# A change to a kernel

A Trainium2 kernel in raw Bass. Each change is traced through the code before it is run; then its result is given, and at the end why.

## The inputs

From the reference program:

~~~python
kernel_name = 'mk_adj_ffn_d1_adj_r2_c822c0'
~~~

The reference program's inputs, by name, type and shape:

~~~text
x: float32 [128, 128, 128]
adj: float32 [128, 128, 128]
L0_gnn_W_rel: float32 [128, 128]
L0_gnn_b_rel: float32 [128]
L0_gnn_W_root: float32 [128, 128]
L0_gnn_ln_gamma: float32 [128]
L0_gnn_ln_beta: float32 [128]
L0_ffn_Wg: float32 [128, 8]
L0_ffn_bg: float32 [8]
L0_ffn_W1: float32 [8, 128, 256]
L0_ffn_b1: float32 [8, 256]
L0_ffn_W2: float32 [8, 256, 128]
L0_ffn_b2: float32 [8, 128]
~~~

## The kernel

This version passes the check below. Parts that the changes do not touch are left out, as marked.

~~~python
from contextlib import ExitStack
import numpy as np
import concourse.bass as bass
from concourse import mybir
F32 = mybir.dt.float32
BF16 = mybir.dt.bfloat16
U32 = mybir.dt.uint32
I32 = mybir.dt.int32
ALU = mybir.AluOpType
ACT = mybir.ActivationFunctionType
AX = mybir.AxisListType
P = 128
GRAPHS = 128
TOKENS = GRAPHS * P
UB = 4
UNITS = GRAPHS // UB
A_DEEP = 8
A_LOOPS = UNITS // A_DEEP
LOADS = 4
DEEP = 4
E = 8
HID = 256
HT = HID // P
EPS = 1e-5
PAIRS = [(a, b) for a in range(E) for b in range(a + 1, E)]
NG = len(PAIRS)
C = 256
CJ = C // P
REGION = C + TOKENS
CHUNKS = (TOKENS - NG) // C + NG
CHUNKS += -CHUNKS % DEEP
CQUADS = CHUNKS // DEEP
ROW = 132
ID, MEAN, RSTD = P, P + 1, P + 2
PACK = HID + HT * P + HT
BIG = 1e38
T_IDENT = 0
T_TRI = T_IDENT + P
T_W = T_TRI + P
T_CODE = T_W + E
T_BASE = T_CODE + NG
T_VALS = T_BASE + NG
T_CHUNK = T_VALS + 4 * NG
T_COLS = T_CHUNK + 1
def constants():
    t = np.zeros((P, T_COLS), np.float32)
    t[:, T_IDENT:T_IDENT + P] = np.eye(P)
    t[:, T_TRI:T_TRI + P] = np.triu(np.ones((P, P)), 1)
    t[:, T_W:T_W + E] = E - np.arange(E)
    t[:, T_CODE:T_CODE + NG] = [(E - a) * E + (E - b) for a, b in PAIRS]
    t[:, T_BASE:T_BASE + NG] = [g * REGION + C for g in range(NG)]
    t[:, T_VALS + NG:T_VALS + 2 * NG] = [a for a, b in PAIRS]
    t[:, T_VALS + 2 * NG:T_VALS + 3 * NG] = [b for a, b in PAIRS]
    t[:, T_VALS + 3 * NG:T_VALS + 4 * NG] = np.arange(NG)
    t[:, T_CHUNK] = np.arange(P)
    ids = (np.arange(P)[:, None] + P * np.arange(GRAPHS)[None, :]).astype(np.uint32)
    pad = np.zeros((P, CJ * ROW), np.uint32)
    pad[:, ID::ROW] = TOKENS
    return t, ids, pad
def back(k, q, d, deep):
    return (k, q - d) if q >= d else (k - 1, q - d + deep)
def exists(k, q, d, deep, n):
    return not isinstance(k, int) or 0 <= deep * k + q - d < n
def unit(k, q, d=0):
    return exists(k, q, d, A_DEEP, UNITS)
def slot(k, q, d=0):
    return exists(k, q, d, A_DEEP, UNITS + 2)
def chunk(k, q, d=0):
    return exists(k, q, d, DEEP, CHUNKS)
def build(nc, x, adj, W_rel, b_rel, W_root, gamma, beta, Wg, bg, W1, b1, W2, b2, table, ids, pad, out):
    rows_dram = nc.dram_tensor("rows_by_group", [NG * REGION, ROW], F32, kind="Internal").ap()
    with ExitStack() as ctx:
        def sb(name, shape, dt=F32):
            return ctx.enter_context(nc.sbuf_tensor(name, shape, dt))
        def sem(name):
            return ctx.enter_context(nc.semaphore(name))
        def sems(name, n):
            return [sem(f"{name}{i}") for i in range(n)]
        tab = sb("tab", [P, T_COLS])
        ident = tab[:, T_IDENT:T_IDENT + P]
        tok_ids = sb("tok_ids", [P, GRAPHS], U32)
        pad_rows = sb("pad_rows", [P, CJ * ROW], U32)
        tri = sb("tri", [P, P], BF16)
        tri_rest = sb("tri_rest", [P, P], BF16)
        ones = sb("ones", [P, P], BF16)
        ones_row = sb("ones_row", [1, P])
        base_row = sb("base_row", [1, 2 * UB, NG])
        w_in = sb("w_in", [P, 2, P])
        w_gam = sb("w_gam", [P, 2, P])
        w_cen = sb("w_cen", [P, 2, P])
        center = sb("center", [P, P])
        gam = sb("gam", [P, 1])
        bet = sb("bet", [P, 1])
        bet_mat = sb("bet_mat", [P, P])
        brel_b = sb("brel_b", [P, P])
        const_b = sb("const_b", [P, 2, P])
        wg_in = sb("wg_in", [P, E])
        wg = sb("wg", [P, E])
        bgb = sb("bgb", [P, E])
        experts = sb("experts", [P, E, PACK])
        b2b = sb("b2b", [P, E, P])
        b2_pair = sb("b2_pair", [P, NG, P])
# ... lines 103 to 108 left out
        rstd = sb("rstd", [P, 2, 3, UB])
        xr_scale = sb("xr_scale", [P, 2, UB])
        xr_bias = sb("xr_bias", [P, 2, UB])
        xT = sb("xT", [P, 2, UB, P])
        aT = sb("aT", [P, 2, UB, P])
        pr = sb("pr", [P, 2, UB, 2, P])
        xr = sb("xr", [P, 2, UB, P])
        row = sb("row", [P, A_DEEP, UB, ROW])
        row_u = row[:, :, :, :].bitcast(U32)
        x1T = sb("x1T", [P, 2, UB, P])
        PB = 2 * UB
# ... lines 120 to 142 left out
        in_end = sb("in_end", [P, NG])
        in_g = sb("in_g", [P, NG])
        at = sb("at", [P, NG])
        last_at = sb("last_at", [P, NG])
        near = sb("near", [P, NG])
        picked = sb("picked", [P, 4, NG])
        chunk_cols = sb("chunk_cols", [P, 4], I32)
        chunk_tab = sb("chunk_tab", [1, CHUNKS * 4], I32)
        rows = sb("rows", [P, DEEP, CJ, ROW])
        rows_u = rows[:, :, :, :].bitcast(U32)
        out_ids = sb("out_ids", [P, DEEP, CJ], U32)
        wbuf = sb("wbuf", [P, DEEP, 2, PACK])
        xs = sb("xs", [P, 2, CJ, P])
        xsT = sb("xsT", [P, 2, C])
        xb = sb("xb", [P, DEEP, CJ, P])
        gT = sb("gT", [P, 2, 2, HT, C])
        ob = sb("ob", [P, DEEP, CJ, P])
        bank = [ctx.enter_context(nc.psum_tensor(f"bank{i}", [P, 512], F32)) for i in range(8)]
        def four(b):
            return b[:, :].rearrange("p (b c) -> p b c", b=UB)
        ps_a, ps_x, ps_c, ps_x1 = four(bank[0]), four(bank[1]), four(bank[2]), four(bank[3])
        ps_pr = [bank[4 + i][:, :].rearrange("p (b w c) -> p b w c", b=2, w=2) for i in range(2)]
        ps_g = bank[6][:, 0:PB * E].rearrange("p (b e) -> p b e", b=PB)
        ps_r = bank[7][:, 0:PB * NG].rearrange("p (b g) -> p b g", b=PB)
        ps_w = bank[4][:, 0:2 * P].rearrange("p (w c) -> p w c", w=2)
        ps_cb = bank[5][:, 0:2 * P].rearrange("p (w c) -> p w c", w=2)
        ps_wg = bank[6][:, 0:E]
        ps_xs = [bank[0][:, 0:C], bank[7][:, 0:C]]
# ... lines 171 to 174 left out
        s_exp = sem("experts_in")
        s_pad = sem("padding_rows_out")
        s_ready = sem("constants_built")
        s_setup = sem("setup_step")
# ... lines 179 to 184 left out
        s_psxT = sem("xT_in_psum")
        s_xT = sem("xT_ready")
        s_pspr = sem("products_in_psum")
        s_pr = sem("products_ready")
        s_conv = sem("conv_in_psum")
        s_bn = sem("bn_step")
        s_var = sem("variances_ready")
        s_std = sem("stds_ready")
        s_rstd = sem("rstds_ready")
# ... lines 194 to 208 left out
        s_scat = sems("rows_scattered", A_DEEP)
        s_tb = sem("chunk_table_step")
        s_tbd = sem("chunk_table_ready")
        s_tbm = sem("chunk_table_in_row")
        s_rows = sems("rows_in", DEEP)
        s_w = sem("weights_copied")
        s_xs = sem("chunk_normed")
        s_xb = sem("rows_used")
        s_psxs = sem("chunk_xT_in_psum")
        s_xsT = sem("chunk_xT_ready")
        s_h = sem("hidden_in_psum")
        s_gel = sem("gelu_ready")
        s_y = sem("y_in_psum")
        s_ob = sem("out_rows_ready")
        s_out = sems("out_rows_scattered", DEEP)
        s_turn_pool = sem("pool_wait_done")
        s_turn_dve = sem("dve_wait_done")
        SMALL = 8
        block = ctx.enter_context(nc.Block())
        @block.sync
        def _(sp):
            sp.dma_start(tab[:, :], table).then_inc(s_tab, 16)
            def load(k, q):
                m, n = q % LOADS, A_DEEP * k + q
                if unit(k, q, LOADS):
                    sp.wait_ge(s_xr, n + 1 - LOADS)
                    sp.wait_ge(s_psxT, n + 1 - LOADS)
                sp.dma_start(xin[:, m], x[bass.ds(UB * A_DEEP * k + UB * q, UB)].rearrange("b p c -> p b c"))\
                    .then_inc(s_x[m], 16)
                sp.dma_start(ain[:, m], adj[bass.ds(UB * A_DEEP * k + UB * q, UB)].rearrange("b p c -> p b c"))\
                    .then_inc(s_adj[m], 16)
            for q in range(A_DEEP):
                load(0, q)
            with sp.Fori(1, A_LOOPS) as k:
                for q in range(A_DEEP):
                    load(k, q)
            sp.wait_ge(s_tbd, 1)
            sp.dma_start(chunk_tab[0:1, :].rearrange("o (c v) -> o c v", v=4), chunk_cols[0:CHUNKS, :])\
                .then_inc(s_tbm, 16)
            sp.wait_ge(s_tbm, 16)
            sp.wait_ge(s_pad, 16)
            for q in range(A_DEEP):
                sp.wait_ge(s_scat[q], 16 * UB * A_LOOPS)
            def load_rows(k, q):
                if chunk(k, q, DEEP):
                    sp.wait_ge(s_xb, DEEP * (k - 1) + q + 1)
                first = sp.value_load(chunk_tab[0:1, bass.ds(4 * (DEEP * k + q), 1)], min_val=0,
                                      max_val=NG * REGION - C)
                sp.dma_start(rows[:, q], rows_dram[bass.ds(first, C)].rearrange("(p j) c -> p j c", j=CJ))\
                    .then_inc(s_rows[q], 16)
            for q in range(DEEP):
                load_rows(0, q)
            with sp.Fori(1, CQUADS) as k:
                for q in range(DEEP):
                    load_rows(k, q)
            for q in range(DEEP):
                sp.wait_ge(s_out[q], 16 * CJ * CQUADS)
        @block.gpsimd
        def _(pool):
            pool.memset(ones[:, :], 1.0).then_inc(s_ready, 1)
            pool.memset(ones_row[:, :], 1.0).then_inc(s_ready, 1)
            pool.memset(zero_g[:, :], 0.0).then_inc(s_ready, 1)
            pool.memset(row[:, :, :, RSTD + 1:ROW], 0.0).then_inc(s_ready, 1)
            pool.memset(mv[:, :, :, :, :], 1.0).then_inc(s_ready, 1)
            pool.wait_ge(s_small, 16 * SMALL)
            def scatter(k, q):
                n, pair = A_DEEP * k + q, A_DEEP // 2 * k + q // 2
                if unit(k, q, A_DEEP):
                    pool.wait_ge(s_scat[q], 16 * UB * k)
                pool.sem_inc(s_turn_pool, 1)
                pool.tensor_copy(row_u[:, q, :, ID], tok_ids[:, bass.ds(UB * A_DEEP * k + UB * q, UB)])\
                    .then_inc(s_rid, 1)
                pool.wait_ge(s_rid, n + 1)
                pool.wait_ge(s_meta, n + 1)
                pool.wait_ge(s_pos, pair + 1)
                pool.sem_inc(s_turn_pool, 1)
                for b in range(UB):
                    g = UB * (q % 2) + b
                    pool.indirect_dma_start(rows_dram,
                                            bass.IndirectOffsetOnAxis(ap=pos[:, q // 2, g:g + 1], axis=0),
                                            row[:, q, b], None).then_inc(s_scat[q], 16)
            for q in range(A_DEEP):
                scatter(0, q)
            with pool.Fori(1, A_LOOPS) as k:
                for q in range(A_DEEP):
                    scatter(k, q)
            def scatter_out(k, q):
                pool.wait_ge(s_ob, DEEP * k + q + 1)
                pool.sem_inc(s_turn_pool, 1)
                for j in range(CJ):
                    pool.indirect_dma_start(out, bass.IndirectOffsetOnAxis(ap=out_ids[:, q, j:j + 1], axis=0),
                                            ob[:, q, j], None, bounds_check=TOKENS - 1, oob_is_err=False)\
                        .then_inc(s_out[q], 16)
            with pool.Fori(0, CQUADS) as k:
                for q in range(DEEP):
                    scatter_out(k, q)
        @block.scalar
        def _(act):
# ... lines 307 to 309 left out
            act.dma_start(w_in[:, 1], W_root).then_inc(s_small, 16)
            act.dma_start(brel_b[:, :], b_rel[None, :].to_broadcast([P, P])).then_inc(s_small, 16)
            act.dma_start(gam[:, :], gamma[:, None]).then_inc(s_small, 16)
            act.dma_start(bet[:, :], beta[:, None]).then_inc(s_small, 16)
            act.dma_start(wg_in[:, :], Wg).then_inc(s_small, 16)
            act.dma_start(bgb[:, :], bg[None, :].to_broadcast([P, E])).then_inc(s_exp, 16)
            act.dma_start(experts[:, :, 0:HID], W1.rearrange("e d h -> d e h")).then_inc(s_exp, 16)
            for k in range(HT):
                act.dma_start(experts[:, :, HID + k * P:HID + (k + 1) * P],
                              W2[:, k * P:(k + 1) * P, :].rearrange("e h d -> h e d")).then_inc(s_exp, 16)
                act.dma_start(experts[:, :, HID + HT * P + k], b1[:, k * P:(k + 1) * P].rearrange("e h -> h e"),
                              allow_slow_non_contiguous=True).then_inc(s_exp, 16)
            act.dma_start(b2b[:, :, :], b2[None, :, :].to_broadcast([P, E, P])).then_inc(s_exp, 16)
            act.wait_ge(s_small, 16 * SMALL)
            act.dma_start(rows_dram.bitcast(U32).rearrange("(g r) c -> g r c", g=NG)[:, 0:C, :]
                          .rearrange("g (p j) c -> p g (j c)", j=CJ),
                          pad_rows[:, None, :].to_broadcast([P, NG, CJ * ROW])).then_inc(s_pad, 16)
            def transposed(k, q):
                n, t = A_DEEP * k + q, q % 2
                act.wait_ge(s_psa, n + 1)
                if unit(k, q, 2):
                    act.wait_ge(s_conv, n - 1)
                act.activation(aT[:, t], ps_a, ACT.Copy).then_inc(s_aT, 1)
                act.wait_ge(s_psxT, n + 1)
                if unit(k, q, 2):
                    act.wait_ge(s_pspr, n - 1)
                act.activation(xT[:, t], ps_x, ACT.Copy).then_inc(s_xT, 1)
            def x1_transposed(k, q):
                n, t = A_DEEP * k + q, q % 2
                act.wait_ge(s_psx1, n + 1)
                if unit(k, q, 2):
                    act.wait_ge(s_gate, n - 1)
                act.activation(x1T[:, t], ps_x1, ACT.Copy).then_inc(s_x1T, 1)
            def residual(k, q):
                n, t = A_DEEP * k + q, q % 2
                act.wait_ge(s_coef, n + 1)
                if unit(k, q, 2):
                    act.wait_ge(s_x1, n - 1)
                for b in range(UB):
                    last = act.activation(xr[:, t, b], xin[:, q % LOADS, b], ACT.Identity,
                                          bias=xr_bias[:, t, b:b + 1], scale=xr_scale[:, t, b:b + 1])
                last.then_inc(s_xr, 1)
            def row_stats(k, q):
                n, t = A_DEEP * k + q, q % 2
                act.wait_ge(s_rstd, n + 3)
                if unit(k, q, A_DEEP):
                    act.wait_ge(s_scat[q], 16 * UB * k)
                act.activation(row[:, q, :, MEAN], mv[:, t, 1, :, 0], ACT.Copy)
                act.activation(row[:, q, :, RSTD], rstd[:, t, 1], ACT.Copy).then_inc(s_meta, 1)
            def stds(k, q):
                n, t = A_DEEP * k + q, q % 2
                act.wait_ge(s_var, n + 1)
                act.activation(std[:, t], var[:, t], ACT.Sqrt).then_inc(s_std, 1)
            def slots(k):
                for q in range(A_DEEP):
                    if unit(k, q):
                        transposed(k, q)
                    if unit(k, q, 2):
                        x1_transposed(*back(k, q, 2, A_DEEP))
                    if unit(k, q, 1):
                        residual(*back(k, q, 1, A_DEEP))
                    if unit(k, q, 3):
                        row_stats(*back(k, q, 3, A_DEEP))
                    if slot(k, q):
                        stds(k, q)
            slots(0)
            with act.Fori(1, A_LOOPS) as k:
                slots(k)
            slots(A_LOOPS)
            def chunk_xT(k, q):
                n, t = DEEP * k + q, q % 2
                act.wait_ge(s_psxs, n + 1)
                if chunk(k, q, 2):
                    act.wait_ge(s_h, n - 1)
                act.activation(xsT[:, t], ps_xs[t], ACT.Copy).then_inc(s_xsT, 1)
            def gelus(k, q):
                n, t = DEEP * k + q, q % 2
                act.wait_ge(s_w, n + 1)
                act.wait_ge(s_h, n + 1)
                if chunk(k, q, 2):
                    act.wait_ge(s_y, n - 1)
                for s in range(2):
                    for h in range(HT):
                        last = act.activation(gT[:, t, s, h], ps_h[t][s][:, h], ACT.Gelu,
                                              bias=wbuf[:, q, s, HID + HT * P + h:HID + HT * P + h + 1])
                last.then_inc(s_gel, 1)
            def chunk_slots(k):
                for q in range(DEEP):
                    chunk_xT(k, q)
                    if chunk(k, q, 1):
                        gelus(*back(k, q, 1, DEEP))
            chunk_slots(0)
            with act.Fori(1, CQUADS) as k:
                chunk_slots(k)
            gelus(*back(CQUADS, 0, 1, DEEP))
        @block.vector
        def _(dve):
            dve.wait_ge(s_tab, 16)
            dve.wait_ge(s_ready, 5)
            dve.tensor_copy(tri[:, :], tab[:, T_TRI:T_TRI + P]).then_inc(s_setup, 1)
            dve.tensor_scalar(tri_rest[:, :], tab[:, T_TRI:T_TRI + P], -1.0, 1.0, ALU.mult, ALU.add)\
                .then_inc(s_setup, 1)
            dve.tensor_copy(base_row[:, :, :], tab[0:1, None, T_BASE:T_BASE + NG].to_broadcast([1, PB, NG]))\
                .then_inc(s_setup, 1)
            dve.tensor_scalar(center[:, :], ident, -1.0 / P, None, ALU.add).then_inc(s_setup, 1)
            dve.wait_ge(s_small, 16 * SMALL)
            dve.tensor_scalar(w_gam[:, :, :], w_in[:, :, :], gam[:, :], None, ALU.mult).then_inc(s_setup, 1)
            dve.tensor_copy(bet_mat[:, :], bet[:, :].to_broadcast([P, P])).then_inc(s_setup, 1)
            dve.wait_ge(s_fold, 1)
            dve.tensor_copy(w_cen[:, :, :], ps_w).then_inc(s_setup, 1)
            dve.tensor_copy(const_b[:, 0], ps_cb[:, 0]).then_inc(s_setup, 1)
            dve.tensor_tensor(const_b[:, 1], ps_cb[:, 1], brel_b[:, :], ALU.add).then_inc(s_setup, 1)
            dve.tensor_copy(wg[:, :], ps_wg).then_inc(s_setup, 1)
            w_bc = tab[:, None, T_W:T_W + E].to_broadcast([P, PB, E])
            def x1(k, q):
                n, t = A_DEEP * k + q, q % 2
                dve.wait_ge(s_conv, n + 1)
                dve.wait_ge(s_xr, n + 1)
                if unit(k, q, A_DEEP):
                    dve.wait_ge(s_scat[q], 16 * UB * k)
                dve.scalar_tensor_tensor(row[:, q, :, 0:P], ps_c, 0.0, xr[:, t], ALU.max, ALU.add)\
                    .then_inc(s_x1, 1)
            def rstds(k, q):
                n, t = A_DEEP * k + q, q % 2
                dve.wait_ge(s_std, n + 1)
                dve.reciprocal(rstd[:, t], std[:, t]).then_inc(s_rstd, 1)
            def coefs(k, q):
                n, t = A_DEEP * k + q, q % 2
                dve.wait_ge(s_rstd, n + 1)
                dve.tensor_scalar(xr_scale[:, t], rstd[:, t, 0], 1.0, None, ALU.add)
                dve.scalar_tensor_tensor(xr_bias[:, t], mv[:, t, 0, :, 0], -1.0, rstd[:, t, 0], ALU.mult, ALU.mult)\
                    .then_inc(s_coef, 1)
            def product(k, q, b):
                n, t = A_DEEP * k + q, q % 2
                if b == 0:
                    dve.wait_ge(s_pspr, n + 1)
                    if unit(k, q, 2):
                        dve.wait_ge(s_conv, n - 1)
                last = dve.scalar_tensor_tensor(pr[:, t, b], ps_pr[b // 2][:, b % 2], rstd[:, t, 2, b:b + 1],
                                                const_b[:, :, :], ALU.mult, ALU.add)
                if b == UB - 1:
                    last.then_inc(s_pr, 1)
            def stats1(k, q, b):
                if b == 0:
                    m = q % LOADS
                    dve.wait_ge(s_x[m], 16 * (A_DEEP // LOADS * k + q // LOADS + 1))
                return dve.bn_stats(st[:, q % 2, 0, b], xin[:, q % LOADS, b])
            def stats2(k, q, b):
                u = (q - 2) % A_DEEP
                if b == 0:
                    dve.wait_ge(s_x1, A_DEEP * k + q - 1)
                return dve.bn_stats(st[:, q % 2, 1, b], row[:, u, b, 0:P])
            def aggregate(k, q, w, b):
                return dve.bn_aggr(mv[:, q % 2, w, b], st[:, q % 2, w, b])
# ... lines 464 to 469 left out
            TOP_STEPS = 13
            def top2(pair):
                def per_graph(v):
                    return v[:, :, None].to_broadcast([P, PB, E])
                base = TOP_STEPS * pair
                def after(i):
                    dve.wait_ge(s_top, base + i)
                dve.wait_ge(s_gate, 2 * pair + 2)
                dve.wait_ge(s_rstd, 2 * pair + 4)
                dve.tensor_tensor(gx[:, :, :].rearrange("p (t b) e -> p t b e", t=2),
                                  ps_g.rearrange("p (t b) e -> p t b e", t=2),
                                  rstd[:, :, 1, :, None].to_broadcast([P, 2, UB, E]), ALU.mult).then_inc(s_gread, 1)
                yield
                dve.wait_ge(s_gread, pair + 1)
# ... lines 484 to 492 left out
                after(3)
                dve.tensor_tensor(eqw[:, :, :], eq[:, :, :], w_bc, ALU.mult).then_inc(s_top, 1)
                yield
                after(4)
# ... lines 497 to 511 left out
                after(9)
                dve.tensor_tensor(eqw[:, :, :], eq[:, :, :], w_bc, ALU.mult).then_inc(s_top, 1)
                yield
                after(10)
# ... lines 516 to 528 left out
                dve.tensor_tensor(onehot[:, :, :], tab[:, None, T_CODE:T_CODE + NG].to_broadcast([P, PB, NG]),
                                  code[:, :, None].to_broadcast([P, PB, NG]), ALU.is_equal).then_inc(s_hot, 1)
                yield
            def ranks_of_own(pair):
                dve.wait_ge(s_rank, pair + 1)
                dve.tensor_tensor(rank_m[:, :, :], ps_r, onehot[:, :, :], ALU.mult).then_inc(s_rread, 1)
            def positions(pair, buf):
                dve.wait_ge(s_rread, pair + 1)
                with nc.allow_low_precision(reason="whole numbers below 2^24, summed in float32"):
                    dve.tensor_reduce(pos[:, buf], rank_m[:, :, :], AX.X, ALU.add).then_inc(s_pos, 1)
            def slots(k):
                for q in range(A_DEEP):
                    n = A_DEEP * k + q
                    choosing = q % 2 == 0 and unit(k, q, 4)
                    placing = q % 2 == 1 and unit(k, q, 5)
                    pair = A_DEEP // 2 * k + q // 2 - 2
                    choice = top2(pair) if choosing else iter(())
                    if unit(k, q, 2):
                        x1(*back(k, q, 2, A_DEEP))
                    if slot(k, q, 1):
                        rstds(*back(k, q, 1, A_DEEP))
                    if placing:
                        ranks_of_own(pair)
                    if slot(k, q):
                        for b in range(UB):
                            if unit(k, q):
                                last = stats1(k, q, b)
                            if b == 0 and unit(k, q, 1):
                                coefs(*back(k, q, 1, A_DEEP))
                            if b > 0:
                                next(choice, None)
                    if placing:
                        positions(pair, (q // 2 - 2) % 4)
                    for b in range(UB):
                        if unit(k, q, 1):
                            product(*back(k, q, 1, A_DEEP), b)
                        next(choice, None)
                    if slot(k, q):
                        for b in range(UB):
                            if unit(k, q, 2):
                                last = stats2(k, q, b)
                            if b % 2:
                                next(choice, None)
                        last.then_inc(s_bn, 1)
                        dve.wait_ge(s_bn, 2 * n + 1)
                        if unit(k, q, 4):
                            dve.wait_ge(s_meta, n - 3)
                        dve.sem_inc(s_turn_dve, 1)
                        for w in range(2):
                            for b in range(UB):
                                if unit(k, q, 2 * w):
                                    last = aggregate(k, q, w, b)
                                if b % 2:
                                    next(choice, None)
                        last.then_inc(s_bn, 1)
                        next(choice, None)
                        variances(k, q)
                    for _ in choice:
                        pass
            dve.wait_ge(s_exp, 16 * (3 + 2 * HT))
            g = 0
            for a in range(E - 1):
# ... lines 591 to 599 left out
            STEPS = 0
            def step(ins):
                nonlocal STEPS
                STEPS += 1
                ins.then_inc(s_tb, 1)
                dve.wait_ge(s_tb, STEPS)
            base = tab[:, T_BASE:T_BASE + NG]
            chunk_no = tab[:, T_CHUNK:T_CHUNK + 1]
            vals = tab[:, T_VALS:T_VALS + 4 * NG].rearrange("p (v g) -> p v g", v=4)
            dve.wait_ge(s_cnt, UNITS // 2)
            step(dve.tensor_tensor(cnt[:, :], ps_r[:, 0], base, ALU.subtract))
            step(dve.tensor_scalar(cnt_up[:, :], cnt[:, :], float(C - 1), None, ALU.add))
            step(dve.tensor_scalar(nch_i[:, :], cnt_up[:, :], C.bit_length() - 1, None, ALU.logical_shift_right))
            step(dve.tensor_copy(nch[:, :], nch_i[:, :]))
# ... lines 614 to 617 left out
            dve.tensor_scalar(at[:, :], c_beg[:, :], chunk_no, -float(C), ALU.subtract, ALU.mult)
            step(dve.tensor_scalar(last_at[:, :], cnt[:, :], -float(C), None, ALU.add))
            dve.tensor_tensor(in_g[:, :], in_beg[:, :], in_end[:, :], ALU.mult)
            step(dve.tensor_tensor(near[:, :], at[:, :], last_at[:, :], ALU.min))
            step(dve.tensor_tensor(vals[:, 0], near[:, :], base, ALU.add))
            step(dve.tensor_tensor(picked[:, :, :], vals, in_g[:, None, :].to_broadcast([P, 4, NG]), ALU.mult))
            with nc.allow_low_precision(reason="whole numbers below 2^24, summed in float32"):
                dve.tensor_reduce(chunk_cols[:, :], picked[:, :, :], AX.X, ALU.add).then_inc(s_tbd, 1)
            dve.wait_ge(s_tbm, 16)
            def value(n, v, top):
                return dve.value_load(chunk_tab[0:1, bass.ds(4 * n + v, 1)], min_val=0, max_val=top)
            def prepare(k, q):
                n, t = DEEP * k + q, q % 2
                if chunk(k, q, DEEP):
                    dve.wait_ge(s_y, n + 1 - DEEP)
                for s in range(2):
                    e = value(n, 1 + s, E - 1)
                    last = dve.tensor_copy(wbuf[:, q, s], experts[:, bass.ds(e, 1)].rearrange("p o c -> p (o c)"))
                last.then_inc(s_w, 1)
                dve.wait_ge(s_rows[q], 16 * k + 16)
                if chunk(k, q, 2):
                    dve.wait_ge(s_psxs, n - 1)
                for j in range(CJ):
                    last = dve.tensor_scalar(xs[:, t, j], rows[:, q, j, 0:P], rows[:, q, j, MEAN:MEAN + 1],
                                             rows[:, q, j, RSTD:RSTD + 1], ALU.subtract, ALU.mult)
                last.then_inc(s_xs, 1)
                g = value(n, 3, NG - 1)
                if chunk(k, q, DEEP):
                    dve.wait_ge(s_out[q], 16 * CJ * k)
                dve.tensor_copy(out_ids[:, q], rows_u[:, q, :, ID])
                dve.tensor_tensor(xb[:, q], rows[:, q, :, 0:P],
                                  b2_pair[:, bass.ds(g, 1)].to_broadcast([P, CJ, P]), ALU.add).then_inc(s_xb, 1)
            def finish(k, q):
                n, t = DEEP * k + q, q % 2
                dve.wait_ge(s_y, n + 1)
                if chunk(k, q, DEEP):
                    dve.wait_ge(s_out[q], 16 * CJ * k)
                dve.wait_ge(s_xb, n + 1)
                dve.tensor_tensor(ob[:, q], ps_y[t], xb[:, q], ALU.add).then_inc(s_ob, 1)
            def chunk_slots(k):
                for q in range(DEEP):
                    if chunk(k, q):
                        prepare(k, q)
                    if chunk(k, q, 3):
                        finish(*back(k, q, 3, DEEP))
            chunk_slots(0)
            with dve.Fori(1, CQUADS) as k:
                chunk_slots(k)
            chunk_slots(CQUADS)
        @block.tensor
        def _(pe):
# ... lines 669 to 682 left out
            def products(k, q):
                n, t = A_DEEP * k + q, q % 2
                pe.wait_ge(s_xT, n + 1)
                if unit(k, q, 1):
                    pe.wait_ge(s_pr, n)
                for b in range(UB):
                    last = pe.matmul(ps_pr[b // 2][:, b % 2], xT[:, t, b], w_cen[:, :, :], start=True, stop=True)
                last.then_inc(s_pspr, 1)
            def conv(k, q):
                n, t = A_DEEP * k + q, q % 2
                pe.wait_ge(s_pr, n + 1)
                if unit(k, q, 1):
                    pe.wait_ge(s_x1, n)
                pe.matmul(ps_c, ident, pr[:, t, :, 1], start=True, stop=False, skip_group_check=True)
                pe.wait_ge(s_aT, n + 1)
                for b in range(UB):
                    last = pe.matmul(ps_c[:, b], aT[:, t, b], pr[:, t, b, 0], start=False, stop=b == UB - 1,
                                     skip_group_check=True)
                last.then_inc(s_conv, 1)
            def x1_transposes(k, q):
                n = A_DEEP * k + q
                pe.wait_ge(s_x1, n + 1)
                if unit(k, q, 1):
                    pe.wait_ge(s_x1T, n)
                for b in range(UB):
                    last = pe.transpose(ps_x1[:, b], row[:, q, b, 0:P], ident)
                last.then_inc(s_psx1, 1)
            def gates(k, q):
                n, t = A_DEEP * k + q, q % 2
                pe.wait_ge(s_x1T, n + 1)
                if t == 0 and unit(k, q, 1):
                    pe.wait_ge(s_gread, A_DEEP // 2 * k + q // 2)
                for b in range(UB):
                    last = pe.matmul(ps_g[:, UB * t + b], x1T[:, t, b], wg[:, :], start=True, stop=True)
                last.then_inc(s_gate, 1)
            def ranks(pair):
                pe.wait_ge(s_hot, pair + 1)
                last = pe.matmul(ps_r, tri[:, :], onehot[:, :, :], start=False, stop=False, skip_group_check=True)
                for b in range(PB - 1):
                    m = PB - 1 - b
                    last = pe.matmul(ps_r[:, b + 1:PB], ones[:, :], onehot[:, b:b + 1].to_broadcast([P, m, NG]),
                                     start=False, stop=False, skip_group_check=True)
                last.then_inc(s_rank, 1)
            def counts(pair):
                pe.wait_ge(s_rread, pair + 1)
                pe.matmul(ps_r, tri_rest[:, :], onehot[:, :, :], start=False, stop=False, skip_group_check=True)
                for b in range(1, PB):
                    last = pe.matmul(ps_r[:, 0:b], ones[:, :], onehot[:, b:b + 1].to_broadcast([P, b, NG]),
                                     start=False, stop=False, skip_group_check=True)
                last.then_inc(s_cnt, 1)
            def slots(k):
                for q in range(A_DEEP):
                    pair = A_DEEP // 2 * k + q // 2
                    if unit(k, q):
                        transposes(k, q)
                    if q % 2 == 1 and unit(k, q, 5):
                        ranks(pair - 2)
                    if unit(k, q, 2):
                        x1_transposes(*back(k, q, 2, A_DEEP))
                    if unit(k, q, 1):
                        conv(*back(k, q, 1, A_DEEP))
                    if unit(k, q):
                        products(k, q)
                    if unit(k, q, 2):
                        gates(*back(k, q, 2, A_DEEP))
                    if q % 2 == 0 and unit(k, q, 6):
                        counts(pair - 3)
            pe.wait_ge(s_tab, 16)
            pe.wait_ge(s_ready, 5)
            pe.wait_ge(s_setup, 6)
            pe.matmul(ps_w, center[:, :], w_gam[:, :, :], start=True, stop=True)
            pe.matmul(ps_cb, bet_mat[:, :], w_in[:, :, :], start=True, stop=True)
            pe.wait_ge(s_small, 16 * SMALL)
            pe.matmul(ps_wg, center[:, :], wg_in[:, :], start=True, stop=True).then_inc(s_fold, 1)
            pe.wait_ge(s_setup, 10)
            pe.matmul(ps_r, ones_row[:, :], base_row[:, :, :], start=True, stop=False, skip_group_check=True)
            slots(0)
            with pe.Fori(1, A_LOOPS) as k:
                slots(k)
            slots(A_LOOPS)
            def chunk_transpose(k, q):
                n, t = DEEP * k + q, q % 2
                pe.wait_ge(s_xs, n + 1)
                if chunk(k, q, 2):
                    pe.wait_ge(s_xsT, n - 1)
                for j in range(CJ):
                    last = pe.transpose(ps_xs[t][:, j * P:(j + 1) * P], xs[:, t, j], ident)
                last.then_inc(s_psxs, 1)
            def up(k, q):
                n, t = DEEP * k + q, q % 2
                pe.wait_ge(s_w, n + 1)
                pe.wait_ge(s_xsT, n + 1)
                if chunk(k, q, 2):
                    pe.wait_ge(s_gel, n - 1)
                for s in range(2):
                    for h in range(HT):
                        last = pe.matmul(ps_h[t][s][:, h], wbuf[:, q, s, h * P:(h + 1) * P], xsT[:, t],
                                         start=True, stop=True)
                last.then_inc(s_h, 1)
            def down(k, q):
# ... lines 783 to 786 left out
                for j in range(CJ):
                    for s in range(2):
                        for h in range(HT):
                            last = pe.matmul(ps_y[t][:, j], gT[:, t, s, h, j * P:(j + 1) * P],
                                             wbuf[:, q, s, HID + h * P:HID + (h + 1) * P],
                                             start=s + h == 0, stop=s + h == HT)
                last.then_inc(s_y, 1)
            def chunk_slots(k):
                for q in range(DEEP):
                    if chunk(k, q):
                        chunk_transpose(k, q)
                    if chunk(k, q, 1):
                        up(*back(k, q, 1, DEEP))
                    if chunk(k, q, 2):
                        down(*back(k, q, 2, DEEP))
# ... lines 802 to 805 left out
INPUTS = ["x", "adj", "L0_gnn_W_rel", "L0_gnn_b_rel", "L0_gnn_W_root", "L0_gnn_ln_gamma", "L0_gnn_ln_beta",
          "L0_ffn_Wg", "L0_ffn_bg", "L0_ffn_W1", "L0_ffn_b1", "L0_ffn_W2", "L0_ffn_b2"]
def kernel(**inputs):
# ... lines 809 to 816 left out
    for name, a in named:
        arrays[f"in_{name}"] = a
        args.append(nc.dram_tensor(f"in_{name}", a.shape, _mybir.dt.from_np(a.dtype), kind="ExternalInput").ap())
    out = nc.dram_tensor("out_rows", (TOKENS, P), _mybir.dt.float32, kind="ExternalOutput").ap()
# ... lines 821 to 824 left out
~~~

## The check

Each version is built for the chip and then run in the instruction-level simulator with its race detector on. The run must end, and the outputs must be finite and agree with the reference within bounds. A version can fail by a data race, a semaphore race, a deadlock, NaN or inf, wrong values, a read of memory that it has not written, or a refusal by the build. The simulator fills memory that was never written with NaN and refuses most reads of bytes that still belong to an earlier tile.

## Change 1, to the kernel above

~~~diff
--- before.py
+++ after.py
@@ -94,6 +94,9 @@
         bet_mat = sb("bet_mat", [P, P])
         brel_b = sb("brel_b", [P, P])
         const_b = sb("const_b", [P, 2, P])
+        part = sb("part", [P, P])
+        const_hml = sb("const_hml", [P, 3, P], BF16)
+        const_k = sb("const_k", [P, P], BF16)
         wg_in = sb("wg_in", [P, E])
         wg = sb("wg", [P, E])
         bgb = sb("bgb", [P, E])
@@ -111,7 +114,8 @@
         xr_bias = sb("xr_bias", [P, 2, UB])
         xT = sb("xT", [P, 2, UB, P])
         aT = sb("aT", [P, 2, UB, P])
-        pr = sb("pr", [P, 2, UB, 2, P])
+        pr = sb("pr", [P, 2, UB, P])
+        root = sb("root", [P, 2, UB, P])
         xr = sb("xr", [P, 2, UB, P])
         row = sb("row", [P, A_DEEP, UB, ROW])
         row_u = row[:, :, :, :].bitcast(U32)
@@ -150,6 +154,7 @@
         chunk_tab = sb("chunk_tab", [1, CHUNKS * 4], I32)
         rows = sb("rows", [P, DEEP, CJ, ROW])
         rows_u = rows[:, :, :, :].bitcast(U32)
+        row_ids = sb("row_ids", [P, DEEP, CJ], U32)
         out_ids = sb("out_ids", [P, DEEP, CJ], U32)
         wbuf = sb("wbuf", [P, DEEP, 2, PACK])
         xs = sb("xs", [P, 2, CJ, P])
@@ -161,7 +166,7 @@
         def four(b):
             return b[:, :].rearrange("p (b c) -> p b c", b=UB)
         ps_a, ps_x, ps_c, ps_x1 = four(bank[0]), four(bank[1]), four(bank[2]), four(bank[3])
-        ps_pr = [bank[4 + i][:, :].rearrange("p (b w c) -> p b w c", b=2, w=2) for i in range(2)]
+        ps_p, ps_q = four(bank[4]), four(bank[5])
         ps_g = bank[6][:, 0:PB * E].rearrange("p (b e) -> p b e", b=PB)
         ps_r = bank[7][:, 0:PB * NG].rearrange("p (b g) -> p b g", b=PB)
         ps_w = bank[4][:, 0:2 * P].rearrange("p (w c) -> p w c", w=2)
@@ -185,7 +190,8 @@
         s_psxT = sem("xT_in_psum")
         s_xT = sem("xT_ready")
         s_pspr = sem("products_in_psum")
-        s_pr = sem("products_ready")
+        s_pr = sem("h_wrel_ready")
+        s_root = sem("z_wroot_ready")
         s_conv = sem("conv_in_psum")
         s_bn = sem("bn_step")
         s_var = sem("variances_ready")
@@ -214,6 +220,8 @@
         s_w = sem("weights_copied")
         s_xs = sem("chunk_normed")
         s_xb = sem("rows_used")
+        s_ids = sem("ids_taken")
+        s_w2 = sem("second_weights_copied")
         s_psxs = sem("chunk_xT_in_psum")
         s_xsT = sem("chunk_xT_ready")
         s_h = sem("hidden_in_psum")
@@ -340,6 +348,15 @@
                 if unit(k, q, 2):
                     act.wait_ge(s_gate, n - 1)
                 act.activation(x1T[:, t], ps_x1, ACT.Copy).then_inc(s_x1T, 1)
+            def roots(k, q):
+                n, t = A_DEEP * k + q, q % 2
+                act.wait_ge(s_rstd, n + 1)
+                act.wait_ge(s_pspr, n + 1)
+                if unit(k, q, 2):
+                    act.wait_ge(s_conv, n - 1)
+                for b in range(UB):
+                    last = act.activation(root[:, t, b], ps_q[:, b], ACT.Copy, scale=rstd[:, t, 2, b:b + 1])
+                last.then_inc(s_root, 1)
             def residual(k, q):
                 n, t = A_DEEP * k + q, q % 2
                 act.wait_ge(s_coef, n + 1)
@@ -367,6 +384,7 @@
                     if unit(k, q, 2):
                         x1_transposed(*back(k, q, 2, A_DEEP))
                     if unit(k, q, 1):
+                        roots(*back(k, q, 1, A_DEEP))
                         residual(*back(k, q, 1, A_DEEP))
                     if unit(k, q, 3):
                         row_stats(*back(k, q, 3, A_DEEP))
@@ -376,6 +394,13 @@
             with act.Fori(1, A_LOOPS) as k:
                 slots(k)
             slots(A_LOOPS)
+            def second_weights(k, q):
+                n = DEEP * k + q
+                if chunk(k, q, DEEP):
+                    act.wait_ge(s_y, n + 1 - DEEP)
+                e = act.value_load(chunk_tab[0:1, bass.ds(4 * n + 2, 1)], min_val=0, max_val=E - 1)
+                act.activation(wbuf[:, q, 1], experts[:, bass.ds(e, 1)].rearrange("p o c -> p (o c)"), ACT.Copy)\
+                    .then_inc(s_w2, 1)
             def chunk_xT(k, q):
                 n, t = DEEP * k + q, q % 2
                 act.wait_ge(s_psxs, n + 1)
@@ -395,9 +420,12 @@
                 last.then_inc(s_gel, 1)
             def chunk_slots(k):
                 for q in range(DEEP):
+                    second_weights(k, q)
                     chunk_xT(k, q)
                     if chunk(k, q, 1):
                         gelus(*back(k, q, 1, DEEP))
+            act.wait_ge(s_tbm, 16)
+            act.wait_ge(s_exp, 16 * (3 + 2 * HT))
             chunk_slots(0)
             with act.Fori(1, CQUADS) as k:
                 chunk_slots(k)
@@ -420,6 +448,23 @@
             dve.tensor_copy(const_b[:, 0], ps_cb[:, 0]).then_inc(s_setup, 1)
             dve.tensor_tensor(const_b[:, 1], ps_cb[:, 1], brel_b[:, :], ALU.add).then_inc(s_setup, 1)
             dve.tensor_copy(wg[:, :], ps_wg).then_inc(s_setup, 1)
+            dve.wait_ge(s_setup, 10)
+            dve.tensor_copy(const_hml[:, 0], const_b[:, 1]).then_inc(s_setup, 1)
+            dve.wait_ge(s_setup, 11)
+            dve.tensor_tensor(part[:, :], const_b[:, 1], const_hml[:, 0], ALU.subtract).then_inc(s_setup, 1)
+            dve.wait_ge(s_setup, 12)
+            dve.tensor_copy(const_hml[:, 1], part[:, :]).then_inc(s_setup, 1)
+            dve.wait_ge(s_setup, 13)
+            dve.tensor_tensor(part[:, :], part[:, :], const_hml[:, 1], ALU.subtract).then_inc(s_setup, 1)
+            dve.wait_ge(s_setup, 14)
+            dve.tensor_copy(const_hml[:, 2], part[:, :]).then_inc(s_setup, 1)
+            dve.wait_ge(s_setup, 15)
+            dve.tensor_scalar(const_k[:, :], const_hml[:, 0], tab[:, T_IDENT:T_IDENT + 1], None, ALU.mult)\
+                .then_inc(s_setup, 1)
+            for i in range(1, 3):
+                dve.wait_ge(s_setup, 15 + i)
+                dve.scalar_tensor_tensor(const_k[:, :], const_hml[:, i], tab[:, T_IDENT + i:T_IDENT + i + 1],
+                                         const_k[:, :], ALU.mult, ALU.add).then_inc(s_setup, 1)
             w_bc = tab[:, None, T_W:T_W + E].to_broadcast([P, PB, E])
             def x1(k, q):
                 n, t = A_DEEP * k + q, q % 2
@@ -445,8 +490,8 @@
                     dve.wait_ge(s_pspr, n + 1)
                     if unit(k, q, 2):
                         dve.wait_ge(s_conv, n - 1)
-                last = dve.scalar_tensor_tensor(pr[:, t, b], ps_pr[b // 2][:, b % 2], rstd[:, t, 2, b:b + 1],
-                                                const_b[:, :, :], ALU.mult, ALU.add)
+                last = dve.scalar_tensor_tensor(pr[:, t, b], ps_p[:, b], rstd[:, t, 2, b:b + 1],
+                                                const_b[:, 0], ALU.mult, ALU.add)
                 if b == UB - 1:
                     last.then_inc(s_pr, 1)
             def stats1(k, q, b):
@@ -630,10 +675,9 @@
                 n, t = DEEP * k + q, q % 2
                 if chunk(k, q, DEEP):
                     dve.wait_ge(s_y, n + 1 - DEEP)
-                for s in range(2):
-                    e = value(n, 1 + s, E - 1)
-                    last = dve.tensor_copy(wbuf[:, q, s], experts[:, bass.ds(e, 1)].rearrange("p o c -> p (o c)"))
-                last.then_inc(s_w, 1)
+                e = value(n, 1, E - 1)
+                dve.tensor_copy(wbuf[:, q, 0], experts[:, bass.ds(e, 1)].rearrange("p o c -> p (o c)"))\
+                    .then_inc(s_w, 1)
                 dve.wait_ge(s_rows[q], 16 * k + 16)
                 if chunk(k, q, 2):
                     dve.wait_ge(s_psxs, n - 1)
@@ -642,9 +686,7 @@
                                              rows[:, q, j, RSTD:RSTD + 1], ALU.subtract, ALU.mult)
                 last.then_inc(s_xs, 1)
                 g = value(n, 3, NG - 1)
-                if chunk(k, q, DEEP):
-                    dve.wait_ge(s_out[q], 16 * CJ * k)
-                dve.tensor_copy(out_ids[:, q], rows_u[:, q, :, ID])
+                dve.tensor_copy(row_ids[:, q], rows_u[:, q, :, ID]).then_inc(s_ids, 1)
                 dve.tensor_tensor(xb[:, q], rows[:, q, :, 0:P],
                                   b2_pair[:, bass.ds(g, 1)].to_broadcast([P, CJ, P]), ALU.add).then_inc(s_xb, 1)
             def finish(k, q):
@@ -652,14 +694,16 @@
                 dve.wait_ge(s_y, n + 1)
                 if chunk(k, q, DEEP):
                     dve.wait_ge(s_out[q], 16 * CJ * k)
+                dve.wait_ge(s_ids, n + 1)
+                dve.tensor_copy(out_ids[:, q], row_ids[:, q])
                 dve.wait_ge(s_xb, n + 1)
                 dve.tensor_tensor(ob[:, q], ps_y[t], xb[:, q], ALU.add).then_inc(s_ob, 1)
             def chunk_slots(k):
                 for q in range(DEEP):
+                    if chunk(k, q, 3):
+                        finish(*back(k, q, 3, DEEP))
                     if chunk(k, q):
                         prepare(k, q)
-                    if chunk(k, q, 3):
-                        finish(*back(k, q, 3, DEEP))
             chunk_slots(0)
             with dve.Fori(1, CQUADS) as k:
                 chunk_slots(k)
@@ -685,18 +729,23 @@
                 pe.wait_ge(s_xT, n + 1)
                 if unit(k, q, 1):
                     pe.wait_ge(s_pr, n)
+                    pe.wait_ge(s_root, n)
                 for b in range(UB):
-                    last = pe.matmul(ps_pr[b // 2][:, b % 2], xT[:, t, b], w_cen[:, :, :], start=True, stop=True)
+                    pe.matmul(ps_p[:, b], xT[:, t, b], w_cen[:, 0], start=True, stop=True)
+                    last = pe.matmul(ps_q[:, b], xT[:, t, b], w_cen[:, 1], start=True, stop=True)
                 last.then_inc(s_pspr, 1)
             def conv(k, q):
                 n, t = A_DEEP * k + q, q % 2
-                pe.wait_ge(s_pr, n + 1)
                 if unit(k, q, 1):
                     pe.wait_ge(s_x1, n)
-                pe.matmul(ps_c, ident, pr[:, t, :, 1], start=True, stop=False, skip_group_check=True)
+                pe.matmul(ps_c, ones[:, :], const_k[:, None, :].to_broadcast([P, UB, P]), start=True, stop=False,
+                          skip_group_check=True)
+                pe.wait_ge(s_root, n + 1)
+                pe.matmul(ps_c, ident, root[:, t], start=False, stop=False, skip_group_check=True)
                 pe.wait_ge(s_aT, n + 1)
+                pe.wait_ge(s_pr, n + 1)
                 for b in range(UB):
-                    last = pe.matmul(ps_c[:, b], aT[:, t, b], pr[:, t, b, 0], start=False, stop=b == UB - 1,
+                    last = pe.matmul(ps_c[:, b], aT[:, t, b], pr[:, t, b], start=False, stop=b == UB - 1,
                                      skip_group_check=True)
                 last.then_inc(s_conv, 1)
             def x1_transposes(k, q):
@@ -739,12 +788,12 @@
                         ranks(pair - 2)
                     if unit(k, q, 2):
                         x1_transposes(*back(k, q, 2, A_DEEP))
+                    if unit(k, q, 2):
+                        gates(*back(k, q, 2, A_DEEP))
                     if unit(k, q, 1):
                         conv(*back(k, q, 1, A_DEEP))
                     if unit(k, q):
                         products(k, q)
-                    if unit(k, q, 2):
-                        gates(*back(k, q, 2, A_DEEP))
                     if q % 2 == 0 and unit(k, q, 6):
                         counts(pair - 3)
             pe.wait_ge(s_tab, 16)
@@ -754,7 +803,7 @@
             pe.matmul(ps_cb, bet_mat[:, :], w_in[:, :, :], start=True, stop=True)
             pe.wait_ge(s_small, 16 * SMALL)
             pe.matmul(ps_wg, center[:, :], wg_in[:, :], start=True, stop=True).then_inc(s_fold, 1)
-            pe.wait_ge(s_setup, 10)
+            pe.wait_ge(s_setup, 18)
             pe.matmul(ps_r, ones_row[:, :], base_row[:, :, :], start=True, stop=False, skip_group_check=True)
             slots(0)
             with pe.Fori(1, A_LOOPS) as k:
@@ -771,6 +820,7 @@
             def up(k, q):
                 n, t = DEEP * k + q, q % 2
                 pe.wait_ge(s_w, n + 1)
+                pe.wait_ge(s_w2, n + 1)
                 pe.wait_ge(s_xsT, n + 1)
                 if chunk(k, q, 2):
                     pe.wait_ge(s_gel, n - 1)
~~~

### Trace

1. Hunks in order.
 - New SBUF: `part`, `const_hml`, `const_k`, `row_ids`, `root`; `pr` loses its width-2 axis.
 - PSUM: `ps_p` is bank 4, `ps_q` bank 5.
 - Semaphores: `s_root`, `s_ids`, `s_w2`.
 - ACT: `roots` inserted before `residual`; `second_weights` writes `wbuf[:, q, 1]`; waits on `s_tbm` and `s_exp`.
 - DVE: eight setup steps; `product` handles only the W_rel half; `prepare` copies one expert, fills `row_ids`, loses its `s_out` wait; `finish` fills `out_ids` and runs before `prepare`.
 - PE: two matmuls per graph in `products`; `conv` seeded from `const_k`, then `root`; `gates` before `conv`; setup wait 18; `up` waits on `s_w2`.

2. Space. `pr` goes from 8 KiB to 4 KiB and `root` takes 4 KiB. The rest adds 512 + 768 + 256 + 32 bytes per partition, which is small.

3. Setup counts. `s_setup` reaches 4 before `s_small`, 6 after `bet_mat`, and 10 after `wg`. The new writes make hml0 = 11, part = 12, hml1 = 13, part = 14, hml2 = 15, const_k = 16, 17, 18. Each is preceded by a wait for the previous count (10 to 15, then `15 + i` = 16, 17). The same-engine read-after-write danger that the Trainium skill's VectorE page reports is met by those waits. PE's `wait_ge(s_setup, 18)` is reachable, since these steps need nothing from PE after `s_fold`.

4. Is the constant right? `bet_mat` has equal columns, so all rows of `ps_cb` are equal, as are those of `brel_b`. Columns 0, 1, 2 of the identity select partitions: `const_k` row 0 is the high part, row 1 the middle, row 2 the low, others 0. Each value is already bf16, so storage is exact. `ones` transposed times `const_k` sums the three rows on every output partition, close to fp32 precision. The broadcast over UB fills 512 columns, one bank.

5. Accumulation in `conv`. The first matmul has `start=True` over all of bank 2; `root` and the `aT` products use `start=False`. By the PSUM page of the Trainium skill, the first one clears the bits and sets them on what it writes, so the later ones add. The sum is adj × (h W_rel) + z W_root + constant, as before. Does the first write overrun a reader? `wait_ge(s_x1, n)` precedes it, covering DVE's read for unit n-1.

6. Banks 4 and 5. `products(n)` writes both; `s_pspr` rises on the last matmul. DVE reads bank 4 and ACT reads bank 5 after `s_pspr >= n+1`. The next `products` waits for `s_pr` and `s_root` at n, so PE overlaps neither reader. Setup readers of `ps_w` and `ps_cb` finish before count 10. Each `start=True` product is a complete group, so clearing neighbours' bits loses nothing. Before the FFN phase, `conv(31)` waits for `s_root` 32 and `s_pr` 32, so both banks have been read.

7. `root` and `rstd` reuse. `roots(n)` waits `s_conv >= n-1`, i.e. conv of n-2, the last reader of that half. Could `rstds(n+2)` overwrite `rstd[:, t]` while `roots(n)` reads? It runs in DVE slot n+3 after `x1(n+1)`, which waits `s_conv >= n+2`; that conv waited `s_root >= n+2`. For the tail, `rstds(32)` follows `x1(31)`, hence root 32. Ordered.

8. Deadlock in phase A, middle slot n = 10. PE: transposes(10), x1_transposes(8), gates(8), conv(9), products(10), counts(2). `gates(8)` needs `s_x1T` 9 from ACT slot 10, after `transposed(10)`, whose conv wait is 9 (unit 8, PE slot 9). It also needs `s_gread` 4, from top2(pair 3) in DVE slot 10 at b = 1, which waits `s_gate` 8 (unit 7, PE slot 9) and `s_rstd` 10 (from `rstds(9)` just above). Nothing there needs conv(9). `roots(9)` needs rstd 10 and pspr 10, both available; `conv(9)` then gets root 10 and pr 10. `products(10)` needs xT 11, already made. Slot 0 runs only transposes and products. In slot 32, gates(30) waits gread 15 from pair 14, chosen in that slot; conv(31) gets roots(31). No cycle. The body of `top2` is partly left out; its printed waits suffice here.

9. `second_weights`. It waits `s_tbm` 16 before `chunk_tab`, and `s_exp` 16·7 = 112; the increments are bgb, W1, four in the loop, b2b = 7. Column 2 is expert b, the former `1 + s` with s = 1. Reuse waits `s_y >= n-3`, i.e. down(n-4). `up` waits `s_w2`, and `gelus` waits `s_h`, which follows it. CHUNKS is 63 + 28 = 91, padded to 92; CQUADS is 23; ACT covers chunks 0 to 91. ACT blocking on `s_tbm` is harmless, since DVE and SP produce it without later ACT work.

10. Deadlock in phase C, n = 10. DVE finish(7) waits `s_y` 8: PE slot 9 runs chunk_transpose(9), up(8), down(7). They need xs 10 (prepare(9), done), w and w2 9, xsT 9, and gel 8 from ACT slot 8. ACT's second_weights(10) needs y 7, from PE slot 8. First trips: finish(0) occurs at q = 3 before prepare(3), needing PE slot 2 only. Last: finishes 89, 90, 91 at q = 0, 1, 2. The body of `down` is left out.

11. The removed `s_out` wait also kept prepare(n) from overwriting `xb[:, q]` before finish(n-4) read it. Is that open now? finish(n-4) runs in slot n-1 before prepare(n-1), whose last `xs` increment feeds chunk_transpose(n-1); PE then does down(n-3), and finish(n-3) waits for it before prepare(n). VectorE is strict FIFO in the skill, and this round trip adds a semaphore path. `row_ids` has the same path.

12. `out_ids` is rewritten in `finish` only after `s_out[q] >= 16*CJ*k`, so the chunk n-4 scatter has completed. `s_ids >= n+1` covers its source. Pool waits `s_ob`, raised by the later DVE instruction in the same function. `rows` is released by `s_xb`, after the `row_ids` copy.

13. Operands. ACT Copy reads PSUM with a [P,1] fp32 scale; the ScalarE page of the Trainium skill allows per-partition pointer scales. DVE bf16 inputs with an fp32 pointer scalar are legal. No Pool instruction gains a PSUM operand.

14. Forecast: the riskiest access is the rewrite of `xb` and `row_ids` after the lost `s_out` wait, closed by `dve.wait_ge(s_y, n + 1)` in the earlier-placed `finish`. No count or cycle fails, so a pass is expected; the remaining doubt lies in builder acceptance of the new ACT forms and in unprinted lines.

Verdict before the run: it passes the check (chance of passing: 82 in 100).

### Result

The version failed with a data race.

~~~text
RaceCondition: Single-core race (core 0)
WRITE(out_rows) without proper synchronization with prior op WRITE(out_rows) that updates out_rows_scattered1 to 32, but this WRITE only waited on out_rows_scattered1 >= 0. Both are SDMA packets (numbered per (queue, engine) ring, over the whole run, in the order their producers registered them): prior is packet #131 on SWDGE queue 0 (qPoolDynamic) engine 8; current is packet #132 on SWDGE queue 0 (qPoolDynamic) engine 0: different SDMA engines of one queue, and nothing but a waited semaphore orders packets across engines. Remedy: wait the earlier DMA's semaphore before issuing the later one,  [cut]
Prior Instruction I-778 :  PL DMACopy out=[dt.float32@out_rows_set:[[128, 16384], [1, 128]]] in=[dt.float32@ob_set+384:[[1024, 128], [1, 128]], dt.uint32@out_ids_set+3:[[8, 128], [1, 1]], R[Pool_val_16383_776]] queue=qPoolDynamic mode=Copy oob_is_err=False cce_op=AluOpType.bypass single_packet=False ant_dge_precooked=False  update:S[out_rows_scattered1]+=16
Current Instruction I-785 :  PL DMACopy out=[dt.float32@out_rows_set:[[128, 16384], [1, 128]]] in=[dt.float32@ob_set+512:[[1024, 128], [1, 128]], dt.uint32@out_ids_set+4:[[8, 128], [1, 1]], R[Pool_val_16383_783]] queue=qPoolDynamic mode=Copy oob_is_err=False cce_op=AluOpType.bypass single_packet=False ant_dge_precooked=False  update:S[out_rows_scattered2]+=16
~~~

## Trying a fix

The prior WRITE, packet #131 (engine 8), reads `ob_set+384` and `out_ids_set+3`: chunk 1, j = 1, raising `out_rows_scattered1` to 32. The current WRITE, #132 (engine 0), reads +512 and +4: chunk 2, j = 0. Its remedy text is cut. `near = min(at, last_at)` pulls a group's last chunk back to its final 256 rows, so neighbouring chunks can name the same tokens. Formerly `prepare(5)` waited `s_out[1] >= 32` before `finish(2)` raised `s_ob` to 3. The change removed that wait and moved `finish` ahead; `finish(2)` now waits for no scatter of chunk 1, whence >= 0. One cure is to make each chunk's scatters wait for the preceding chunk's full count. `scatter_out` is the place: every chunk passes it, the tail included, and DVE keeps its new order. Phase A's scatter is unchanged.

~~~diff
--- before.py
+++ after.py
@@ -303,4 +303,5 @@
             def scatter_out(k, q):
                 pool.wait_ge(s_ob, DEEP * k + q + 1)
+                pool.wait_ge(s_out[(q - 1) % DEEP], 16 * CJ * k + 16 * CJ * min(q, 1))
                 pool.sem_inc(s_turn_pool, 1)
                 for j in range(CJ):
~~~

For q above 0 the wait is 32(k + 1) on the preceding semaphore; for q = 0 it is 32k on `s_out[3]`, zero at the start. Both scatters of the previous chunk are counted, and Pool issues that semaphore's next increments only after the wait, so no semaphore race or cycle arises. No space is added. The remaining risk is a second fault in later chunks, whose reuse of `xb`, `wbuf` and `row_ids` the stopped run had hardly reached. Chance of passing: 89 in 100.

The patched version passed the check.

The pass confirms that waiting for chunk n-1's scatters clears the race; the patched version was not run on a chip. It cures the fault and keeps the change. Scatters of neighbouring chunks can no longer overlap, even where they name different rows, a freedom the base version lacked too except for its last three chunks. The same wait in `finish`, before `s_ob` rises, is another place, but it would hold VectorE.

## Why change 1 failed

Two DMAs that write the same DRAM rows need to be ordered, here by a waited completion semaphore between them. The DMA page of the Trainium skill says that nothing orders DMAs across engines, so Pool's issue order is no substitute. Before the change, for m from 1 to 88, the wait of `prepare(m + 3)` on chunk m-1's scatter stood ahead of `finish(m)`. By the code both writes compute the same row with the same expert pair, so a chip would likely store equal values (not run).

The trace in hindsight. Step 11 asked what the removed wait protected but looked only at `xb` and `row_ids`. Step 12 then said "`out_ids` is rewritten in `finish` only after `s_out[q] >= 16*CJ*k`, so the chunk n-4 scatter has completed". That is true of the buffer, but chunk n-1 is the one that matters for `out`. It was assumed, without a check, that different chunks write different rows of `out`.

No step visited `step(dve.tensor_tensor(near[:, :], at[:, :], last_at[:, :], ALU.min))`. A group of 600 rows would start its chunks at 0, 256 and 344, so 168 rows repeat. This takes `c_beg` to be the number of the group's first chunk; the lines that compute it are left out. Running the old slot n = 5 by hand, in its old order, would have shown the lost wait.

Step 14 called the rewrite of `xb` and `row_ids` the riskiest access and expected a pass; the access that failed was the write to the rows of `out`. Steps 3, 8 and 9 hold on recount.

To carry over. When a semaphore wait on a scatter's completion is removed or moved past another call, list the DRAM rows that successive scatters write as well as the SBUF buffers freed. Check whether clamped last chunks make those rows overlap.
